# A change to a kernel

A Trainium2 kernel in raw Bass. Each change is traced through the code before it is run; then its result is given, and at the end why.

## The inputs

From the reference program:

~~~python
kernel_name = 'mk_flamingo_gated_d2_seqx_r4_4aa9a5'
~~~

The reference program's inputs, by name, type and shape:

~~~text
x: float32 [16, 256, 256]
ctx_768: float32 [16, 256, 192]
mask_BxS2_bk0: bool [16, 256]
g_xattn: float32 [2]
g_ffn: float32 [2]
L0_xattn_ln_x_g: float32 [192]
L0_xattn_ln_x_b: float32 [192]
L0_xattn_ln_l_g: float32 [256]
L0_xattn_ln_l_b: float32 [256]
L0_xattn_qn_g: float32 [64]
L0_xattn_kn_g: float32 [64]
L0_xattn_Wq: float32 [256, 256]
L0_xattn_Wkv: float32 [512, 192]
L0_xattn_Wlkv: float32 [512, 256]
L0_xattn_Wo: float32 [256, 256]
L0_xattn_bo: float32 [256]
L0_ffn_Wg: float32 [8, 256]
L0_ffn_W1: float32 [8, 352, 256]
L0_ffn_W2: float32 [8, 352, 256]
L0_ffn_W3: float32 [8, 256, 352]
L0_ffn_Ws1: float32 [352, 256]
L0_ffn_Ws2: float32 [352, 256]
L0_ffn_Ws3: float32 [256, 352]
L1_xattn_Wq: float32 [256, 256]
L1_xattn_bq: float32 [256]
L1_xattn_Wk: float32 [192, 256]
L1_xattn_bk: float32 [256]
L1_xattn_Wv: float32 [192, 256]
L1_xattn_bv: float32 [256]
L1_ffn_w_red: float32 [256, 16]
L1_ffn_wg: float32 [8, 16]
L1_ffn_W1: float32 [8, 256, 512]
L1_ffn_b1: float32 [8, 512]
L1_ffn_W2: float32 [8, 512, 256]
L1_ffn_b2: float32 [8, 256]
~~~

## The kernel

This version passes the check below. Parts that the changes do not touch are left out, as marked.

~~~python
import itertools
import numpy as np
import concourse.bass as bass
from concourse import mybir
from contextlib import ExitStack
F32 = mybir.dt.float32
F16 = mybir.dt.float16
I32 = mybir.dt.int32
U8 = mybir.dt.uint8
ALU = mybir.AluOpType
ACT = mybir.ActivationFunctionType
AX = mybir.AxisListType
ds = bass.ds
P = 128
B, S, C = 16, 256, 256
DC = 192
H, D = 4, 64
T = S // P
KC = C // P
NT = B * T
NTOK = B * S
E = 8
# ... lines 23 to 27 left out
REG = NTOK + P
SHARED = E * REG
DUMMY0 = SHARED + NTOK
DUMMY1 = E * REG
# ... lines 32 to 35 left out
TOKEN, NUMBER, SCALE, W1 = C, 2 * C, 2 * C + 1, 2 * C + 2
EPS = 1e-5
BIG = 1e30
class Chain:
    def __init__(self, eng, sem, base=0):
        self.eng, self.sem, self.base, self.n = eng, sem, base, 0
    def link(self, ins):
        self.mark(ins)
        self.wait()
    def mark(self, ins):
        self.n += 1
        ins.then_inc(self.sem, 1)
    def wait(self):
        self.eng.wait_ge(self.sem, self.base + self.n)
# ... lines 50 to 56 left out
def program(nc, a, out):
    root = ExitStack()
    with root:
        def sb(name, shape, dt=F32, ctx=root):
            return ctx.enter_context(nc.sbuf_tensor(name, shape, dt))
        def sem(name, ctx=root):
            return ctx.enter_context(nc.semaphore(name))
# ... lines 64 to 72 stand in the diff
        g["triu"] = sb("strictly_upper", [P, P], F16)
        g["headsel"] = sb("head_select", [P, 2])
# ... lines 75 to 78 left out
        g["gate"] = sb("tanh_gates", [P, 4])
# ... lines 80 to 83 left out
        g["RUN1"] = sb("running1", [P, E])
        g["tabrow"] = sb("tile_rows", [1, TILES0], I32)
# ... lines 86 to 91 stand in the diff
            g["w13l"] = sb("w13_low", [P, KC * (E + 1) * 2 * F0], F16, l0)
            g["w2h"] = sb("w2_high", [P, 3 * (E + 1) * C], F16, l0)
            g["w2l"] = sb("w2_low", [P, 3 * (E + 1) * C], F16, l0)
# ... lines 95 to 111 left out
def phase_constants(nc, a, g):
    with ExitStack() as c:
        sem = lambda n: phase_semaphore(nc, g, n)
        filled, chosen, gates_in, gates_done = sem("c_filled"), sem("c_chosen"), sem("c_gates_in"), sem("c_gates_done")
        graw = c.enter_context(nc.sbuf_tensor("gates_raw", [P, 4], F32))
        with nc.Block() as block:
            @block.sync
            def _(sp):
                sp.dma_start(graw[:, 0:2], a["g_xattn"].rearrange("(o n) -> o n", o=1).to_broadcast([P, 2])).then_inc(gates_in, 16)
                sp.dma_start(graw[:, 2:4], a["g_ffn"].rearrange("(o n) -> o n", o=1).to_broadcast([P, 2])).then_inc(gates_in, 16)
# ... lines 122 to 150 left out
class Weights:
    def __init__(self, nc, g, a, c):
        self.g, self.parts, self.F, self.EW = g, 2 * (E + 1), 2 * F0, E + 1
# ... lines 154 to 158 left out
        sem = lambda n: phase_semaphore(nc, g, f"w0_{n}")
        self.landed = [sem(f"landed{p}") for p in range(2)]
# ... lines 161 to 165 left out
        for _, rows, chunk, place in self.second[q]:
            yield self.stage2[q][0:rows, place * C:(place + 1) * C], rows, C, self.high2, self.low2, chunk * self.EW * C + expert * (C // 2)
    def load(self, sp, j, q):
        sp.wait_ge(self.low_done, count(j - 1))
        sp.dma_start(self.stage1[q][:], self.first_rows[ds(j * P, P), :]).then_inc(self.landed[q], 16)
        for row, rows, _, place in self.second[q]:
            sp.dma_start(self.stage2[q][0:rows, place * C:(place + 1) * C],
                         self.second_rows[ds((j - q) * (F0 // 2) + row, rows), :]).then_inc(self.landed[q], 16)
# ... lines 174 to 177 left out
        for stage, rows, width, high, _, at in self.pieces(j, q):
# ... lines 179 to 182 left out
        for stage, rows, width, high, low, at in self.pieces(j, q):
            ins = v.scalar_tensor_tensor(low[0:rows, ds(at, width)], stage, WSCALE, high[0:rows, ds(at, width)], ALU.mult, ALU.subtract)
        ins.then_inc(self.low_done, 1)
class NextWeights:
# ... lines 187 to 192 left out
        sem = lambda n: phase_semaphore(nc, g, f"w1_{n}")
        self.landed = [sem(f"landed{p}") for p in range(4)]
# ... lines 195 to 199 left out
    def load(self, sp, i, q):
        if not isinstance(i, int) or i >= 4:
            sp.wait_ge(self.low_done, i - 2)
        if q < 2:
            rows = self.first_rows[ds((i - q) * (P // 4), P), q * C:(q + 1) * C]
        else:
            rows = self.second_rows[ds((i - q) * (P // 2) + (q - 2) * P, P), :]
        sp.dma_start(self.stage[q][:], rows).then_inc(self.landed[q], 16)
# ... lines 208 to 212 left out
    def low(self, v, i, q):
        high, low, at = self.place(i, q)
        v.wait_ge(self.high_done, i + 1)
        v.scalar_tensor_tensor(low[:, ds(at, C)], self.stage[q][:], WSCALE, high[:, ds(at, C)], ALU.mult, ALU.subtract).then_inc(self.low_done, 1)
def count(value):
    return max(value, 0) if isinstance(value, int) else value
def within(i, n):
    return not isinstance(i, int) or 0 <= i < n
def over_batches(eng, first, step, last=B - 3, peeled=4):
# ... lines 222 to 229 left out
class Route:
    def __init__(self, nc, g, c, tag, K, SL, PR, RUN, rows, wg):
        self.nc, self.g, self.K, self.SL, self.PR, self.RUN, self.rows, self.wg = nc, g, K, SL, PR, RUN, rows, wg
        sb = lambda n, s, d=F32: c.enter_context(nc.sbuf_tensor(f"{tag}_{n}", s, d))
        sem = lambda n: phase_semaphore(nc, g, f"{tag}_{n}")
        self.mv = sb("mean_var", [P, T, 2])
        self.st = sb("stats", [P, T, 6])
        self.rstd = sb("rstd", [P, T])
# ... lines 238 to 243 left out
        self.A = sb("assigned", [P, T, E], F16)
        self.d = sb("shifted", [P, T, E + 1])
        self.ex = sb("exps", [P, T, E + 1])
        self.sum = sb("expsum", [P, T])
# ... lines 248 to 259 stand in the diff
        self.cols_ready = sem("cols_ready")
        self.logits_ready = sem("logits_ready")
# ... lines 262 to 268 left out
        self.scattered = [sem(f"scattered{p}") for p in range(2)]
        self.stored = [sem(f"stored{p}") for p in range(2)]
# ... lines 271 to 276 left out
        ch = Chain(pool, self.pool_step, n * 2)
# ... lines 278 to 282 left out
    def vector_stats(self, v, n, x):
        ch = Chain(v, self.stat_step, n * T)
        v.sem_inc(self.g["carried_v"], 1)
        for t in range(T):
            ch.mark(v.bn_stats(self.st[:, t, :], x[:, t, :]))
        ch.wait()
        v.sem_inc(self.g["carried_v"], 1)
# ... lines 290 to 308 stand in the diff
        act.wait_ge(self.z_turned, n + 1)
        act.activation(self.zT[:], bank, ACT.Copy).then_inc(self.cols_ready, 1)
    def pe_logits(self, pe, n, bank):
# ... lines 312 to 316 left out
    def pe_prefix(self, pe, n, bank):
# ... lines 318 to 323 left out
        pe.matmul(bank[:, 2, :], g["ones"][:], self.A[:, 1, :], start=False, stop=True).then_inc(self.prefix_ready, 1)
# ... lines 325 to 328 left out
        ch = Chain(v, self.step, n * self.steps)
        bc = lambda x: x.unsqueeze(2).to_broadcast([P, T, E])
        def link(ins):
            ch.mark(ins)
            if beside:
                beside(ch.n - 1)
            ch.wait()
# ... lines 336 to 358 left out
    def vector_slots(self, v, n, p, prefix, beside=None):
        ch = Chain(v, self.step, n * self.steps)
        ch.n = self.chosen_steps
        links = itertools.count()
        def link(ins):
            ch.mark(ins)
            if beside:
                beside(next(links))
            ch.wait()
        v.wait_ge(self.exp_ready, n + 1)
# ... lines 369 to 376 stand in the diff
            ch.mark(v.tensor_tensor(self.PR[:, ds(n * T, T), 1], self.sum[:], self.ex[:, :, E], ALU.mult))
        v.wait_ge(self.prefix_ready, n + 1)
        link(v.tensor_tensor(self.pos[:], prefix[:, 0:T, :], self.RUN[:].unsqueeze(1).to_broadcast([P, T, E]), ALU.add))
        ch.mark(v.tensor_tensor(self.RUN[:], self.RUN[:], prefix[:, T, :], ALU.add))
# ... lines 381 to 389 left out
        assert ch.n == self.steps, ch.n
    def act_tokens(self, act, n, p):
# ... lines 392 to 407 stand in the diff
            if shared:
                eng.wait_ge(self.stored[p], (B // 2) * 16)
class Table:
    def __init__(self, nc, g, c, layer, space):
        self.g, self.layer = g, layer
        self.RUN, self.routed, self.dummy, self.rows = ((g["RUN0"], ROUTED0, DUMMY0, g["z0"]), (g["RUN1"], ROUTED1, DUMMY1, g["z1"]))[layer]
        self.tiles = tiles = TILES0 if layer == 0 else ROUTED1
        self.E1 = E1 = E + 1
        sem = lambda n: phase_semaphore(nc, g, f"t{layer}_{n}")
# ... lines 417 to 424 left out
        self.after, self.part, self.more = take(self.routed, E1), take(self.routed, E1), take(E, NT)
        self.tiota, self.tf, self.jiota, self.jf = take(tiles, dt=I32), take(tiles), take(NT, dt=I32), take(NT)
        self.cnt, self.nt, self.before, self.base, self.steps = take(E), take(E), take(E1), take(E1), take(E1)
        self.row, self.ex, self.runi = take(tiles), take(tiles), take(E, dt=I32)
        self.iotas, self.numbered, self.step, self.run_ready, self.padded = (sem(x) for x in ("iotas", "numbered", "step", "run_ready", "padded"))
    def pool_iotas(self, pool):
        pool.iota(self.jiota, pattern=[[P, NT]], base=0, channel_multiplier=0).then_inc(self.iotas, 1)
        pool.iota(self.tiota, pattern=[[1, self.tiles]], base=0, channel_multiplier=0).then_inc(self.iotas, 1)
    def vector_numbers(self, v):
# ... lines 434 to 438 left out
        v.memset(self.base[:, E:self.E1], float(self.dummy)).then_inc(self.numbered, 1)
    def vector_table(self, v):
        RUN, g, tiles, routed, E1, dummy = self.RUN, self.g, self.tiles, self.routed, self.E1, self.dummy
        tf, jf, cnt, more, nt, before, base, steps = self.tf, self.jf, self.cnt, self.more, self.nt, self.before, self.base, self.steps
        after, part, row, ex = self.after, self.part, self.row, self.ex
        ch = Chain(v, self.step)
# ... lines 445 to 467 left out
        ch.mark(v.tensor_copy(g["tabrow"][:, 0:tiles], row[0:1, :]))
        ch.link(v.tensor_copy(g["tabexp"][:, 0:tiles], ex[0:1, :]))
    def pad(self, eng, experts):
# ... lines 471 to 477 stand in the diff
    NS1 = DC - P
    with ExitStack() as c:
        sb = lambda n, s, d=F32: c.enter_context(nc.sbuf_tensor(f"a0_{n}", s, d))
        pb = lambda n: c.enter_context(nc.psum_tensor(f"a0_{n}", [P, 512], F32))
        sem = lambda n: phase_semaphore(nc, g, f"a0_{n}")
        halves = lambda n, shape: [sb(f"{n}_{x}", shape, F16) for x in ("high", "low")]
# ... lines 484 to 490 left out
        bo = sb("bo", [P, C])
        cin = [sb(f"ctx_in{p}", [P, T, DC]) for p in range(2)]
        st, mv, r1, r2 = sb("stats", [P, 4, 6]), sb("mean_var", [P, 4, 2]), sb("rstd", [P, 4]), sb("rstd2", [P, 2])
# ... lines 494 to 504 left out
        kTs = [halves(f"k_cols{p}", [P, 2, 2 * S]) for p in range(2)]
        va = [sb(f"v_ones{p}", [P, 4, H, D + 1]) for p in range(2)]
        pm = [sb(f"probs{i}", [P, 4, S]) for i in range(2)]
        rs = sb("o_rsum", [P, T, H])
# ... lines 509 to 515 stand in the diff
        TA, TB = pb("tail_cols"), pb("tail_rows")
        SC = [pb("scores0"), pb("scores1")]
        O = [pb("out0"), pb("out1")]
        rt = Route(nc, g, c, "r0", 2, g["SL0"], g["PR0"], g["RUN0"], g["z0"], wg)
        weights, table, dummies_padded = Weights(nc, g, a, c), Table(nc, g, c, 0, [x[:].rearrange("p j s -> p (j s)") for x in (pm[0], pm[1], ksq)]), sem("dummies_padded")
        consts_in, consts_ready, const_step = sem("consts_in"), sem("consts_ready"), sem("const_step")
        landed = [sem(f"landed{p}") for p in range(2)]
        s1_stats, s1_rstd, s1_norm, s1_turned, s1_cols = (sem(f"s1_{x}") for x in ("stats", "rstd", "norm", "turned", "cols"))
# ... lines 524 to 528 left out
        s2_on, s2_turned, s2_cols, s2_wo, s2_read = (sem(f"s2_{x}") for x in ("on", "turned", "cols", "wo", "read"))
# ... lines 530 to 542 left out
        with nc.Block() as block:
            @block.sync
            def _(sp):
                def load(m, p):
                    sp.wait_ge(landed[p], count((m - p) * 16))
                    sp.dma_start(g["XR"][:, ds(m * T, T), :], a["x"][ds(m * S, S), :].rearrange("(t p) c -> p t c", p=P)).then_inc(landed[p], 16)
# ... lines 549 to 556 stand in the diff
                    if isinstance(n, int) and n == 2:
                        pad_dummies(sp, g, g["z0"], DUMMY0, dummies_padded)
# ... lines 559 to 568 stand in the diff
                rt.finish(sp, True)
                sp.wait_ge(dummies_padded, 16 * E)
            @block.gpsimd
            def _(pool):
                def rstd(m):
# ... lines 574 to 597 left out
                def step(n, q):
# ... lines 599 to 608 left out
                    if isinstance(n, int) and n == B + 1:
                        pool.wait_ge(pv, 8 * B)
# ... lines 611 to 616 stand in the diff
                act.wait_ge(consts_in, n_consts)
                for w, halved in split:
                    act.activation(halved[0], w, ACT.Copy, scale=WSCALE).then_inc(w_high, 1)
# ... lines 620 to 630 left out
                def front_lat_high(m):
                    act.wait_ge(s1_cols, 2 * m + 1)
                    act.activation(lTs[0][:], lT[:], ACT.Copy).then_inc(s1_high, 1)
# ... lines 634 to 638 left out
                def front_q_tokens(m):
                    act.wait_ge(s1_qn, count(m))
                    act.wait_ge(proj_ready, 4 * m + 1)
                    act.activation(qs[:].rearrange("p h d -> p (h d)"), RB[0][:], ACT.Copy, scale=1.0 / WSCALE).then_inc(freed_act, 1)
                def front_k(m, p, i):
# ... lines 644 to 648 left out
                    act.activation(kTs[p][0][:, i, :], RB[1 - i][:], ACT.Copy, scale=1.0 / WSCALE).then_inc(freed_act, 1)
# ... lines 650 to 668 left out
                def step(n, q):
                    core, front, tail = within(n, B), within(n + 1, B), within(n - 1, B)
# ... lines 671 to 699 left out
                        exps_of(n, q, 6)
                    if tail:
# ... lines 702 to 707 stand in the diff
                        front_q(n + 1, 1 - q)
                    if within(n + 2, B):
# ... lines 710 to 713 left out
            def _(v):
                def split_weights():
                    for i, (w, halved) in enumerate(split):
                        v.wait_ge(w_high, i + 1)
                        v.scalar_tensor_tensor(halved[1], w, WSCALE, halved[0], ALU.mult, ALU.subtract).then_inc(w_low, 1)
# ... lines 719 to 721 left out
                    ch.link(v.tensor_scalar(gate64[:], g["gate"][:, 0:1], 1.0 / WSCALE, None, ALU.mult))
# ... lines 723 to 729 left out
                    ch.link(v.tensor_scalar(bo[:], bo[:], g["gate"][:, 0:1], None, ALU.mult))
# ... lines 731 to 735 left out
                def pre_stats(m, p, i):
                    if i == 0:
                        chains["front"] = Chain(v, d0, m * D0)
                        v.wait_ge(landed[p], (m - p) * 16 + 32)
# ... lines 740 to 759 left out
                        ins = v.tensor_scalar(xn[:, i - 2, :], XRTile(g["XR"], m)[:, i - 2, :], mv[:, i - 2, 0:1], r1[:, i - 2:i - 1], ALU.subtract, ALU.mult)
# ... lines 761 to 809 left out
                def tail_on(m):
                    chains["tail"].wait()
                    v.wait_ge(s2_turned, count(m))
                    for t in range(T):
                        ins = v.tensor_tensor(on[:, t, :].rearrange("p (h d) -> p h d", h=H), ov[t][:, :, 0:D],
                                              rs[:, t, :].unsqueeze(2).to_broadcast([P, H, D]), ALU.mult)
                    ins.then_inc(s2_on, 1)
                def tail_x1(m):
# ... lines 818 to 826 stand in the diff
                    front, tail = within(n + 1, B), within(n - 1, B)
                    m = n - 1
# ... lines 829 to 856 left out
                    if tail:
                        tail_x1(m)
# ... lines 859 to 865 stand in the diff
                    if within(n - 2, B):
                        rt.vector_slots(v, n - 2, q, TB[:, 128:128 + (T + 1) * E].rearrange("p (t e) -> p t e", t=T + 1), beside_slots)
# ... lines 868 to 888 left out
            def _(pe):
                pe.wait_ge(consts_in, n_consts)
                ident = g["ident"]
# ... lines 892 to 912 left out
                def project_k(m, i):
                    bank = RB[1 - i]
# ... lines 915 to 997 left out
                def step(n, q):
                    core, front, tail = within(n, B), within(n + 1, B), within(n - 1, B)
# ... lines 1000 to 1037 left out
                        products(n, q, 4)
                    if front:
                        project_v_ctx(f)
# ... lines 1041 to 1047 stand in the diff
                        project_v_lat_key_sums(f)
                    if core:
                        score(n, q, 7)
# ... lines 1051 to 1056 left out
                    if tail:
                        pe.wait_ge(rt.prefix_read, count(m))
# ... lines 1059 to 1064 left out
class XRTile:
    def __init__(self, xr, n):
        self.xr, self.n = xr, n
    def __getitem__(self, k):
        _, t, _ = k
# ... lines 1070 to 1076 stand in the diff
        self.register = [eng.alloc_register(f"{name}{z}") for z in range(4)]
        self.looping, self.loaded = False, {}
    def at(self, i):
        return self.table[0:1, ds(i, 1)]
# ... lines 1081 to 1098 left out
def over_tiles(eng, step, n, experts=None, next_weights=None):
# ... lines 1100 to 1122 left out
def phase_experts(nc, a, g, layer, out=None):
    if layer == 0:
        tiles, F, zd, yd, EW = TILES0, F0, g["z0"], g["y0"], E + 1
        wh, wl, uh, ul, NF = g["w13h"], g["w13l"], g["w2h"], g["w2l"], 2
        chunks = F0_CHUNKS
    else:
        tiles, F, zd, yd, EW = ROUTED1, F1, g["z1"], None, E
        wh, wl, uh, ul, NF = g["v1h"], g["v1l"], g["v2h"], g["v2l"], 1
        chunks = [(k * P, P) for k in range(F1 // P)]
    NCH = len(chunks)
    HW = NCH * P
    rows = zd.shape[0]
    with ExitStack() as c:
        sb = lambda n, s, d=F32: c.enter_context(nc.sbuf_tensor(f"e{layer}_{n}", s, d))
        pb = lambda n: c.enter_context(nc.psum_tensor(f"e{layer}_{n}", [P, 512], F32))
# ... lines 1138 to 1159 stand in the diff
        next_weights = NextWeights(nc, g, a, c) if layer == 0 else None
        FIRST, AHEAD = NextWeights.FIRST, NextWeights.AHEAD
        def next_piece(s, ahead, filling):
            return layer == 0 and filling and within(s - FIRST + ahead, NextWeights.PIECES)
# ... lines 1164 to 1166 left out
        with nc.Block() as block:
            @block.sync
            def _(sp):
                def step(s, q, filling):
# ... lines 1171 to 1183 stand in the diff
                        sp.dma_start(yd[ds(i * P, P), :], ys[p][:]).then_inc(stored[p], 16)
                    if next_piece(s, AHEAD, filling):
                        next_weights.load(sp, s - FIRST + AHEAD, (q + AHEAD) % 4)
                over_tiles(sp, step, tiles, None, next_weights)
                for p in range(NY):
                    sp.wait_ge(stored[p], 16 * len(range(p, tiles, NY)))
            @block.gpsimd
            def _(pool):
                def step(s, q, filling):
                    i, p = s - 2, (q - 2) % NY
                    if within(i, tiles):
                        pool.wait_ge(y_out, i + 1)
                        pool.sem_inc(g["carried"], 1)
                        pool.indirect_dma_start(out, bass.IndirectOffsetOnAxis(ap=number[p][:], axis=0), ys[p][:], None,
                                                bounds_check=NTOK - 1, oob_is_err=False).then_inc(stored[p], 16)
                if layer == 1:
                    over_tiles(pool, step, tiles)
            @block.tensor
            def _(pe):
# ... lines 1203 to 1229 stand in the diff
                        pe.wait_ge(hidden_done, i + 1)
                        for n, (o, m) in enumerate(chunks):
                            ins = pe.transpose(HT[p % NH][0:m, n * P:(n + 1) * P], hs[p][:, o:o + m], g["ident"][:])
                        ins.then_inc(h_turned, 1)
                    i, p = s - 2, q % 2
                    if within(i, tiles):
# ... lines 1236 to 1238 left out
                        for n, (o, m) in enumerate(chunks):
                            off = e * C + n * EW * C if layer == 0 else e * (NCH * C) + n * C
                            for x, w in ((hh, uh), (hh, ul), (hl, uh)):
                                ins = pe.matmul(Y[p][:, 0:C], x[p][0:m, n, :], w[0:m, ds(off, C)],
                                                start=(n == 0 and x is hh and w is uh), stop=(n == NCH - 1 and x is hl))
                        ins.then_inc(y_done, 1)
                over_tiles(pe, step, tiles, experts, next_weights)
# ... lines 1246 to 1256 stand in the diff
                            act.wait_ge(hidden_done, count(i))
                            act.wait_ge(first_done, i + 1)
                            act.activation(act_out[:], GU[p][0][:, 0:F], ACT.Silu, scale=1.0 / WSCALE).then_inc(act_done, 1)
                        else:
                            act.wait_ge(h_turned, count(i - 1))
                            act.wait_ge(biased, i + 1)
                            act.activation(hs[p][:], act_out[:], ACT.Gelu).then_inc(hidden_done, 1)
                    i, p = s - 1, (q + 1) % 2
                    if within(i, tiles):
                        act.wait_ge(y_done, count(i - 1))
                        act.wait_ge(h_turned, i + 1)
                        act.activation(hh[p][:].rearrange("p k s -> p (k s)"), HT[p % NH][:, 0:HW], ACT.Copy).then_inc(hhigh, 1)
                    i, p = s - 2, q % 2
                    if within(i, tiles) and layer == 0:
                        act.wait_ge(stored[p], count((i - p) * 8))
                        act.wait_ge(y_done, i + 1)
                        act.activation(ys[p][:], Y[p][:, 0:C], ACT.Copy, scale=1.0 / WSCALE).then_inc(y_out, 1)
# ... lines 1274 to 1277 left out
            def _(v):
# ... lines 1279 to 1289 left out
                for bank in HT:
                    v.memset(bank[:], 0.0).then_inc(blank, 1)
                experts = experts_on(v)
                def step(s, q, filling):
# ... lines 1294 to 1296 left out
                    if within(i, tiles) and layer == 1:
                        e = experts.of(0)
                        v.wait_ge(hidden_done, count(i))
                        v.wait_ge(first_done, i + 1)
# ... lines 1301 to 1311 stand in the diff
                        v.wait_ge(act_done, i + 1)
                        v.scalar_tensor_tensor(hs[p][:], GU[p][1][:, 0:F], 1.0 / WSCALE, act_out[:], ALU.mult, ALU.mult).then_inc(hidden_done, 1)
                    i, p = s - 1, (q + 1) % 2
                    if within(i, tiles):
                        v.wait_ge(y_done, count(i - 1))
                        v.wait_ge(hhigh, i + 1)
                        v.tensor_tensor(hl[p][:].rearrange("p k s -> p (k s)"), HT[p % NH][:, 0:HW], hh[p][:].rearrange("p k s -> p (k s)"), ALU.subtract).then_inc(hlow, 1)
                    i, p = s - 2, q % 2
                    if within(i, tiles) and layer == 1:
# ... lines 1321 to 1323 left out
                        v.wait_ge(stored[y], count((i - y) * (16 // NY)))
                        v.wait_ge(y_out, count(i - 1))
                        v.wait_ge(tokens_landed[y], (i - y) * (16 // NZ) + 16)
                        v.wait_ge(y_done, i + 1)
                        v.scalar_tensor_tensor(yb[p][:], Y[p][:, 0:C], 1.0 / WSCALE, g["b2"][:, ds(e * C, C)], ALU.mult, ALU.add).then_inc(y_biased, 1)
                        v.tensor_copy(number[y][:], token[:, NUMBER - TOKEN:NUMBER - TOKEN + 1])
                        v.wait_ge(y_biased, i + 1)
                        v.scalar_tensor_tensor(ys[y][:], yb[p][:], token[:, SCALE - TOKEN:SCALE - TOKEN + 1], token[:, 0:C], ALU.mult, ALU.add).then_inc(y_out, 1)
# ... lines 1332 to 1334 left out
def gather(pool, idx, k, t, rows, dst, done):
    pool.indirect_dma_start(dst, None, rows, bass.IndirectOffsetOnAxis(ap=idx[:, k, t:t + 1], axis=0)).then_inc(done, 16)
def phase_attn1(nc, a, g):
    with ExitStack() as c:
        sb = lambda n, s, d=F32: c.enter_context(nc.sbuf_tensor(f"a1_{n}", s, d))
        pb = lambda n: c.enter_context(nc.psum_tensor(f"a1_{n}", [P, 512], F32))
        sem = lambda n: phase_semaphore(nc, g, f"a1_{n}")
# ... lines 1342 to 1354 left out
        st, mv, r1 = sb("stats", [P, T, 6]), sb("mean_var", [P, T, 2]), sb("rstd", [P, T])
# ... lines 1356 to 1364 left out
        SC, PT, O, R = pb("scores"), pb("prob_turn"), pb("out"), pb("route")
        rt = Route(nc, g, c, "r1", 1, None, None, g["RUN1"], g["z1"], wg)
# ... lines 1367 to 1384 left out
        with nc.Block() as block:
# ... lines 1386 to 1413 left out
            def _(pool):
# ... lines 1415 to 1421 left out
                def rstd(m):
# ... lines 1423 to 1428 left out
                def step(n, q):
# ... lines 1430 to 1436 left out
                    if within(n + 2, B):
                        rstd(n + 2)
                    if isinstance(n, int) and n == B + 1:
# ... lines 1440 to 1445 stand in the diff
                act.wait_ge(consts_in, n_consts)
                def joint_weights():
                    act.wait_ge(joined, 1)
                    act.activation(wqk[:].rearrange("p k d -> p (k d)"), WB[:, 0:KC * (DC + 1)], ACT.Copy).then_inc(joint_ready, 1)
# ... lines 1450 to 1467 left out
                def copy_v(m, p):
                    act.wait_ge(pv, count(m - 1))
                    act.wait_ge(proj_ready, 2 * m + 2)
                    act.activation(vt[p][:].rearrange("p t c -> p (t c)"), BT[:], ACT.Copy).then_inc(v_tokens, 1)
# ... lines 1472 to 1477 left out
                def prob_columns(n):
                    act.wait_ge(pv, count(n))
                    act.wait_ge(p_turned, n + 1)
                    act.activation(pT[:].rearrange("p j s -> p (j s)"), PT[:], ACT.Copy).then_inc(p_cols, 1)
                def step(n, q):
                    core, front, tail = within(n, B), within(n + 1, B), within(n - 1, B)
# ... lines 1484 to 1492 left out
                        prob_columns(n)
                    if within(n - 2, B):
# ... lines 1495 to 1500 stand in the diff
                over_batches(act, -1, step)
                table.pad(act, range(1, E, 2))
            @block.vector
            def _(v):
# ... lines 1505 to 1527 left out
                def slots(m, p):
                    v.wait_ge(gathered[p], count((m - p) * 32))
                    v.tensor_copy(pr[p][:], g["PR0"][:, ds(m * T, T), :])
                    v.tensor_copy(idx[p][:].rearrange("p k t -> p t k"), g["SL0"][:, ds(m * T, T), :]).then_inc(slots_ready, 1)
                def x2_step(m, p, i):
                    xr = g["XR"][:, ds(m * T, T), :]
# ... lines 1534 to 1543 left out
                        ch.mark(v.scalar_tensor_tensor(xr, ysh[p][:], g["gate"][:, 2:3], xr, ALU.mult, ALU.add))
# ... lines 1545 to 1571 left out
                    ch.link(v.tensor_scalar(rs[:], rs[:], g["gate"][:, 1:2], None, ALU.mult))
                def x3(m):
# ... lines 1574 to 1576 left out
                    xr = XRTile(g["XR"], m)
# ... lines 1578 to 1582 left out
                def step(n, q):
                    core, front, tail = within(n, B), within(n + 1, B), within(n - 1, B)
# ... lines 1585 to 1592 left out
                    elif within(n + 2, B):
                        for i in range(D1):
                            x2_step(n + 2, q, i)
# ... lines 1596 to 1602 stand in the diff
                        table.vector_numbers(v)
                    if within(n - 2, B):
                        rt.vector_slots(v, n - 2, q, R[:, 128:128 + (T + 1) * E].rearrange("p (t e) -> p t e", t=T + 1))
# ... lines 1606 to 1616 left out
            def _(pe):
                ident = g["ident"]
# ... lines 1619 to 1629 left out
                def router():
                    pe.wait_ge(consts_ready, 1)
                    pe.transpose(R[0:16, 0:E], wg1[:], ident[0:E, 0:E]).then_inc(wg_turned, 1)
# ... lines 1633 to 1681 left out
                def step(n, q):
                    core, front, tail = within(n, B), within(n + 1, B), within(n - 1, B)
# ... lines 1684 to 1693 left out
                    if within(n - 2, B):
                        pe.wait_ge(rt.idx_ready, count(n - 2))
# ... lines 1696 to 1701 left out
                        project_v(n + 1, 1 - q)
                    if within(n - 2, B):
# ... lines 1704 to 1710 stand in the diff
def lay_out(inputs):
    i = {k: np.asarray(v) for k, v in inputs.items()}
# ... lines 1713 to 1746 left out
~~~

## The check

Each version is built for the chip and then run in the instruction-level simulator with its race detector on. The run must end, and the outputs must be finite and agree with the reference within bounds. A version can fail by a data race, a semaphore race, a deadlock, NaN or inf, wrong values, a read of memory that it has not written, or a refusal by the build. The simulator fills memory that was never written with NaN and refuses most reads of bytes that still belong to an earlier tile.

## Change 1, to the kernel above

~~~diff
--- before.py
+++ after.py
@@ -64,9 +64,9 @@
         def dram(name, shape, dt=F32):
             return nc.dram_tensor(name, shape, dt, kind="Internal").ap()
         g = {"semaphores": []}
-        g["z0"] = dram("z0_rows", (DUMMY0 + E * P, C))
+        g["z0"] = dram("z0_rows", (DUMMY0 + E * P, 2 * C), F16)
         g["y0"] = dram("y0_rows", (TILES0 * P, C))
-        g["z1"] = dram("z1_rows", (DUMMY1 + E * P, W1))
+        g["z1"] = dram("z1_rows", (DUMMY1 + E * P, 2 * W1), F16)
         g["XR"] = sb("residual", [P, NT, C])
         g["ident"] = sb("ident", [P, P])
         g["ones"] = sb("ones", [P, P], F16)
@@ -86,6 +86,7 @@
         g["tabexp"] = sb("tile_experts", [1, TILES0], I32)
         g["carried"], g["carried_v"], g["carried_a"] = sem("carried_pool"), sem("carried_dve"), sem("carried_act")
         g["padding"] = sb("padding_rows", [P, W1])
+        g["padding16"] = g["padding"][:].bitcast(F16)
         with ExitStack() as l1, ExitStack() as l0:
             right = lambda name, shape, dt: l1.enter_context(nc.sbuf_tensor(name, shape, dt, side="right"))
             g["w13h"] = sb("w13_high", [P, KC * (E + 1) * 2 * F0], F16, l0)
@@ -248,12 +249,16 @@
         self.pos = sb("position", [P, T, E])
         self.slf = sb("slot_f", [P, T, K])
         self.idx = [sb(f"slot_idx{p}", [P, K, T], I32) for p in range(2)]
-        self.z = [sb(f"z_tokens{p}", [P, T, rows.shape[1]]) for p in range(2)]
+        self.z = sb("z_tokens", [P, T, C])
+        self.zrow = [sb(f"z_halves{p}", [P, T, rows.shape[1] // 2]) for p in range(2)]
+        halves = lambda p: [self.zrow[p][:, t, 0:C].bitcast(F16) for t in range(T)]
+        self.zhalf = [halves(p) for p in range(2)]
         self.zT = sb("z_cols", [P, KC, S])
         self.stats_ready = sem("stats_ready")
         self.rstd_ready = sem("rstd_ready")
         self.z_ready = sem("z_ready")
         self.z_turned = sem("z_turned")
+        self.z_high, self.z_low = sem("z_high"), sem("z_low")
         if K == 1:
             self.number = sb("token_numbers", [P, T])
             self.tokens_copied = sem("tokens_copied")
@@ -290,19 +295,31 @@
         for t in range(T):
             ins = v.bn_aggr(self.mv[:, t, :], self.st[:, t, :])
         ins.then_inc(self.stats_ready, 1)
-    def vector_z(self, v, n, p, x, shared):
+    def vector_z(self, v, n, x):
         v.wait_ge(self.rstd_ready, n + 1)
-        v.wait_ge(self.scattered[p], count((n - p) * (8 * self.K * T)))
+        v.wait_ge(self.z_turned, count(n))
+        v.wait_ge(self.z_low, count(n))
+        for t in range(T):
+            ins = v.tensor_scalar(self.z[:, t, :], x[:, t, :], self.mv[:, t, 0:1], self.rstd[:, t:t + 1], ALU.subtract, ALU.mult)
+        ins.then_inc(self.z_ready, 1)
+    def act_z_high(self, act, n, p, shared):
+        act.wait_ge(self.scattered[p], count((n - p) * (8 * self.K * T)))
         if shared:
-            v.wait_ge(self.stored[p], count((n - p) * 8))
+            act.wait_ge(self.stored[p], count((n - p) * 8))
+        act.wait_ge(self.z_ready, n + 1)
         for t in range(T):
-            ins = v.tensor_scalar(self.z[p][:, t, 0:C], x[:, t, :], self.mv[:, t, 0:1], self.rstd[:, t:t + 1], ALU.subtract, ALU.mult)
-        ins.then_inc(self.z_ready, 1)
-    def pe_turn(self, pe, n, p, bank):
+            ins = act.activation(self.zhalf[p][t][:, 0:C], self.z[:, t, :], ACT.Copy)
+        ins.then_inc(self.z_high, 1)
+    def pool_z_low(self, pool, n, p):
+        pool.wait_ge(self.z_high, n + 1)
+        for t in range(T):
+            ins = pool.tensor_tensor(self.zhalf[p][t][:, C:2 * C], self.z[:, t, :], self.zhalf[p][t][:, 0:C], ALU.subtract)
+        ins.then_inc(self.z_low, 1)
+    def pe_turn(self, pe, n, bank):
         pe.wait_ge(self.z_ready, n + 1)
         for k in range(KC):
             for t in range(T):
-                ins = pe.transpose(bank[:, k, t * P:(t + 1) * P], self.z[p][:, t, k * P:(k + 1) * P], self.g["ident"][:])
+                ins = pe.transpose(bank[:, k, t * P:(t + 1) * P], self.z[:, t, k * P:(k + 1) * P], self.g["ident"][:])
         ins.then_inc(self.z_turned, 1)
     def act_cols(self, act, n, bank):
         act.wait_ge(self.logits_ready, count(n))
@@ -369,8 +386,9 @@
         link(v.tensor_reduce(self.sum[:], self.ex[:, :, 0:E], AX.X, ALU.add))
         link(v.reciprocal(self.sum[:], self.sum[:]))
         if self.K == 1:
-            ch.mark(v.tensor_scalar(self.z[p][:, :, SCALE], self.sum[:], self.g["gate"][:, 3:4], None, ALU.mult))
-            ch.mark(v.tensor_copy(self.z[p][:, :, NUMBER], self.number[:]))
+            v.wait_ge(self.z_high, n + 1)
+            ch.mark(v.tensor_scalar(self.zrow[p][:, :, SCALE], self.sum[:], self.g["gate"][:, 3:4], None, ALU.mult))
+            ch.mark(v.tensor_copy(self.zrow[p][:, :, NUMBER], self.number[:]))
             ch.mark(v.tensor_scalar(self.number[:], self.number[:], float(S), None, ALU.add))
         else:
             ch.mark(v.tensor_copy(self.PR[:, ds(n * T, T), 0], self.sum[:]))
@@ -392,16 +410,17 @@
         act.wait_ge(self.scattered[p], count((n - p) * (8 * T)))
         act.wait_ge(self.stats_ready, n + 1)
         act.sem_inc(self.g["carried_a"], 1)
-        act.activation(self.z[p][:, :, TOKEN:TOKEN + C], self.g["XR"][:, ds(n * T, T), :], ACT.Copy).then_inc(self.tokens_copied, 1)
+        act.activation(self.zrow[p][:, :, TOKEN:TOKEN + C], self.g["XR"][:, ds(n * T, T), :], ACT.Copy).then_inc(self.tokens_copied, 1)
     def pool_scatter(self, pool, n, p):
         if self.K == 1:
             pool.wait_ge(self.tokens_copied, n + 1)
+        pool.wait_ge(self.z_low, n + 1)
         pool.wait_ge(self.idx_ready, n + 1)
         pool.sem_inc(self.g["carried"], 1)
         for k in range(self.K):
             for t in range(T):
                 pool.indirect_dma_start(self.rows, bass.IndirectOffsetOnAxis(ap=self.idx[p][:, k, t:t + 1], axis=0),
-                                        self.z[p][:, t, :], None).then_inc(self.scattered[p], 16)
+                                        self.zrow[p][:, t, :].bitcast(F16), None).then_inc(self.scattered[p], 16)
     def finish(self, eng, shared):
         for p in range(2):
             eng.wait_ge(self.scattered[p], (B // 2) * self.K * T * 16)
@@ -471,7 +490,7 @@
         eng.wait_ge(self.run_ready, 1)
         for e in experts:
             r = eng.value_load(self.runi[0:1, e:e + 1], min_val=e * REG, max_val=e * REG + NTOK)
-            eng.dma_start(self.rows[ds(r, P), :], self.g["padding"][:, 0:self.rows.shape[1]]).then_inc(self.padded, 16)
+            eng.dma_start(self.rows[ds(r, P), :], self.g["padding16"][:, 0:self.rows.shape[1]]).then_inc(self.padded, 16)
     def finish(self, eng):
         eng.wait_ge(self.padded, 16 * E)
 def phase_attn0(nc, a, g):
@@ -509,7 +528,6 @@
         on = sb("o_norm", [P, T, C])
         onTs = halves("o_cols", [P, KC, S])
         gate64 = sb("gate_over_64", [P, 1])
-        xo = sb("x_mid", [P, T, C])
         wq, wo = qn[:].rearrange("p t c -> p (t c)").rearrange("p (k c) -> p k c", k=KC), on[:].rearrange("p t c -> p (t c)").rearrange("p (k c) -> p k c", k=KC)
         wl, wc = (x[:].rearrange("p j s -> p (j s)").rearrange("p (k c) -> p k c", k=KC) for x in pm)
         RB = [pb("front0"), pb("front1")]
@@ -549,8 +567,8 @@
                     sp.wait_ge(s1_norm, count(m - 1))
                     sp.dma_start(cin[p][:], a["ctx"][ds(m * S, S), :].rearrange("(t p) c -> p t c", p=P)).then_inc(landed[p], 16)
                 def store(m, p):
-                    sp.wait_ge(rt.z_ready, m + 1)
-                    sp.dma_start(g["z0"][ds(m * S + SHARED, S), :].rearrange("(t p) c -> p t c", p=P), rt.z[p][:]).then_inc(rt.stored[p], 16)
+                    sp.wait_ge(rt.z_low, m + 1)
+                    sp.dma_start(g["z0"][ds(m * S + SHARED, S), :].rearrange("(t p) c -> p t c", p=P), rt.zrow[p][:].bitcast(F16)).then_inc(rt.stored[p], 16)
                 def step(n, q):
                     if within(n + 3, B):
                         load(n + 3, 1 - q)
@@ -559,10 +577,10 @@
                     if isinstance(n, int) and n == -3:
                         for dst, src in loads:
                             sp.dma_start(dst, src).then_inc(consts_in, 16)
+                    if within(n + 3, weights.parts):
+                        weights.load(sp, n + 3, 1 - q)
                     if within(n - 1, B):
                         store(n - 1, 1 - q)
-                    if within(n + 3, weights.parts):
-                        weights.load(sp, n + 3, 1 - q)
                 over_batches(sp, -3, step, B - 4)
                 table.pad(sp, range(0, E, 2))
                 table.finish(sp)
@@ -611,6 +629,8 @@
                         table.pool_iotas(pool)
                     if within(n - 2, B):
                         rt.pool_scatter(pool, n - 2, q)
+                    if within(n - 1, B):
+                        rt.pool_z_low(pool, n - 1, 1 - q)
                 over_batches(pool, -2, step)
             @block.scalar
             def _(act):
@@ -702,6 +722,8 @@
                         rt.act_cols(act, n - 1, TA[:].rearrange("p (k s) -> p k s", k=KC))
                     if core:
                         exps_of(n, q, 7)
+                    if tail:
+                        rt.act_z_high(act, n - 1, 1 - q, True)
                     if isinstance(n, int) and n == -1:
                         act.wait_ge(consts_ready, 1)
                     if front:
@@ -818,9 +840,9 @@
                     ch = chains["tail"]
                     xr = g["XR"][:, ds(m * T, T), :]
                     v.wait_ge(s2_wo, m + 1)
-                    ch.link(v.scalar_tensor_tensor(xo[:], TB[:].rearrange("p (t c) -> p t c", t=T), gate64[:, 0:1], xr, ALU.mult, ALU.add))
+                    ch.link(v.scalar_tensor_tensor(xr, TB[:].rearrange("p (t c) -> p t c", t=T), gate64[:, 0:1], xr, ALU.mult, ALU.add))
                     v.sem_inc(s2_read, 1)
-                    ch.link(v.tensor_tensor(xr, xo[:], bo[:].unsqueeze(1).to_broadcast([P, T, C]), ALU.add))
+                    ch.link(v.tensor_tensor(xr, xr, bo[:].unsqueeze(1).to_broadcast([P, T, C]), ALU.add))
                     assert ch.n == D2, ch.n
                     rt.vector_stats(v, m, XRTile(g["XR"], m))
                 def step(n, q):
@@ -859,7 +881,7 @@
                     if front:
                         front_k_low(n + 1, 1 - q, 0)
                     if tail:
-                        rt.vector_z(v, m, 1 - q, XRTile(g["XR"], m), True)
+                        rt.vector_z(v, m, XRTile(g["XR"], m))
                     def beside_slots(i):
                         if within(n + 2, B) and i < 4:
                             pre_norm(n + 2, q, i)
@@ -1041,7 +1063,7 @@
                     if core:
                         score(n, q, 6)
                     if tail:
-                        rt.pe_turn(pe, m, 1 - q, TA[:].rearrange("p (k s) -> p k s", k=KC))
+                        rt.pe_turn(pe, m, TA[:].rearrange("p (k s) -> p k s", k=KC))
                     if core:
                         products(n, q, 5)
                     if front:
@@ -1070,7 +1092,7 @@
         return self.xr[:, ds(self.n * T + t, 1), :].rearrange("p o c -> p (o c)")
 def pad_dummies(sp, g, rows, dummy, done):
     for d in range(E):
-        sp.dma_start(rows[dummy + d * P:dummy + (d + 1) * P, :], g["padding"][:, 0:rows.shape[1]]).then_inc(done, 16)
+        sp.dma_start(rows[dummy + d * P:dummy + (d + 1) * P, :], g["padding16"][:, 0:rows.shape[1]]).then_inc(done, 16)
 class TileExperts:
     def __init__(self, eng, name, table, n, top):
         self.eng, self.table, self.n, self.top = eng, table, n, top
@@ -1138,22 +1160,21 @@
         sem = lambda n: phase_semaphore(nc, g, f"e{layer}_{n}")
         NZ = 4
         NY = 2 if layer == 0 else 4
-        zs = [sb(f"z_rows{p}", [P, C]) for p in range(NZ)]
-        tokens = [sb(f"token_rows{p}", [P, W1 - TOKEN]) for p in range(NZ)]
-        xh = [sb(f"z_high{p}", [P, KC, P], F16) for p in range(2)]
-        xl = [sb(f"z_low{p}", [P, KC, P], F16) for p in range(2)]
+        zT = [sb(f"z_cols{p}", [P, 2 * KC, P], F16) for p in range(NZ)]
+        xh, xl = [z[:, 0:KC, :] for z in zT], [z[:, KC:2 * KC, :] for z in zT]
+        tokens = [sb(f"token_rows{p}", [P, W1 - TOKEN]) for p in range(NZ)] if layer else None
         act_out = sb("act_out", [P, F])
         hs = [sb(f"hidden{p}", [P, F]) for p in range(2)]
         hh = [sb(f"hidden_high{p}", [P, NCH, P], F16) for p in range(2)]
         hl = [sb(f"hidden_low{p}", [P, NCH, P], F16) for p in range(2)]
         ys = [sb(f"y_rows{p}", [P, C]) for p in range(NY)]
         yb, number = [sb(f"y_biased{p}", [P, C]) for p in range(2)], [sb(f"token_numbers{p}", [P, 1], I32) for p in range(NY)]
-        ZT, Y = pb("z_cols"), [pb(f"y{p}") for p in range(2)]
+        Y = [pb(f"y{p}") for p in range(2)]
         NH = 1 if layer == 0 else 2
         HT = [pb(f"hidden_cols{p}") for p in range(NH)]
         GU = [[pb(f"first{f}_{p}") for f in range(NF)] for p in range(2)]
         landed, stored = [sem(f"landed{p}") for p in range(NZ)], [sem(f"stored{p}") for p in range(NY)]
-        turned, zhigh, zlow, first_done, act_done, hidden_done = (sem(x) for x in ("turned", "zhigh", "zlow", "first_done", "act_done", "hidden_done"))
+        first_done, act_done, hidden_done = (sem(x) for x in ("first_done", "act_done", "hidden_done"))
         h_turned, hhigh, hlow, y_done, y_out, blank = (sem(x) for x in ("h_turned", "hhigh", "hlow", "y_done", "y_out", "blank"))
         tokens_landed = [sem(f"tokens_landed{p}") for p in range(NZ)]
         biased, y_biased, slot_step = sem("biased"), sem("y_biased"), sem("slot_step")
@@ -1171,13 +1192,13 @@
                     i, p = s + 3, (q + 3) % NZ
                     if within(i, tiles):
                         r = sp.value_load(g["tabrow"][0:1, ds(i, 1)], min_val=0, max_val=rows - P)
-                        sp.wait_ge(turned, count(i - NZ + 1))
-                        sp.dma_start(zs[p][:], zd[ds(r, P), 0:C]).then_inc(landed[p], 16)
+                        sp.wait_ge(first_done, count(i - NZ + 1))
+                        sp.dma_start_transpose(zT[p][:], zd[ds(r, P), 0:2 * C]).then_inc(landed[p], 16)
                     i, p = s + 1, (q + 1) % NZ
                     if within(i, tiles) and layer == 1:
                         r = sp.value_load(g["tabrow"][0:1, ds(i, 1)], min_val=0, max_val=rows - P)
                         sp.wait_ge(y_out, count(i - NZ + 1))
-                        sp.dma_start(tokens[p][:], zd[ds(r, P), TOKEN:W1]).then_inc(tokens_landed[p], 16)
+                        sp.dma_start(tokens[p][:].bitcast(F16), zd[ds(r, P), 2 * TOKEN:2 * W1]).then_inc(tokens_landed[p], 16)
                     i, p = s - 2, (q + 2) % 2
                     if within(i, tiles) and layer == 0:
                         sp.wait_ge(y_out, i + 1)
@@ -1203,27 +1224,19 @@
                 pe.wait_ge(blank, NH)
                 experts = experts_on(pe)
                 def step(s, q, filling):
-                    i, p = s, q % 2
+                    i, p, z = s, q % 2, q % NZ
                     if within(i, tiles):
                         e = experts.of(0)
                         pe.wait_ge(hidden_done, count(i - 1))
-                        pe.wait_ge(zlow, i + 1)
+                        pe.wait_ge(landed[z], (i - z) * (16 // NZ) + 16)
                         for k in range(KC):
                             for x, w in ((xh, wh), (xh, wl), (xl, wh)):
                                 for f in range(NF):
                                     off = e * (NF * F) + (k * EW * NF * F + f * F) if layer == 0 else e * (KC * F1P) + k * F1P
-                                    ins = pe.matmul(GU[p][f][:, 0:F], x[p][:, k, :], w[:, ds(off, F)],
+                                    ins = pe.matmul(GU[p][f][:, 0:F], x[z][:, k, :], w[:, ds(off, F)],
                                                     start=(k == 0 and x is xh and w is wh), stop=(k == KC - 1 and x is xl))
                         ins.then_inc(first_done, 1)
                     experts.ahead()
-                    i, p = s + 1, (q + 1) % 2
-                    if within(i, tiles):
-                        z = (q + 1) % NZ
-                        pe.wait_ge(landed[z], (i - z) * (16 // NZ) + 16)
-                        pe.wait_ge(zlow, count(i))
-                        for k in range(KC):
-                            ins = pe.transpose(ZT[:, k * P:(k + 1) * P], zs[z][:, k * P:(k + 1) * P], g["ident"][:])
-                        ins.then_inc(turned, 1)
                     i, p = s - 1, (q + 1) % 2
                     if within(i, tiles):
                         pe.wait_ge(hlow, count(i - NH + 1))
@@ -1246,11 +1259,6 @@
             @block.scalar
             def _(act):
                 def step(s, q, filling):
-                    i, p = s + 1, (q + 1) % 2
-                    if within(i, tiles):
-                        act.wait_ge(first_done, count(i - 1))
-                        act.wait_ge(turned, i + 1)
-                        act.activation(xh[p][:].rearrange("p k s -> p (k s)"), ZT[:, 0:KC * P], ACT.Copy).then_inc(zhigh, 1)
                     i, p = s, q % 2
                     if within(i, tiles):
                         if layer == 0:
@@ -1301,11 +1309,6 @@
                         v.scalar_tensor_tensor(act_out[:], GU[p][0][:, 0:F], 1.0 / WSCALE, g["b1"][:, ds(e * F, F)], ALU.mult, ALU.add).then_inc(biased, 1)
                     if layer == 1:
                         experts.ahead()
-                    i, p = s + 1, (q + 1) % 2
-                    if within(i, tiles):
-                        v.wait_ge(first_done, count(i - 1))
-                        v.wait_ge(zhigh, i + 1)
-                        v.tensor_tensor(xl[p][:].rearrange("p k s -> p (k s)"), ZT[:, 0:KC * P], xh[p][:].rearrange("p k s -> p (k s)"), ALU.subtract).then_inc(zlow, 1)
                     i, p = s, q % 2
                     if within(i, tiles) and layer == 0:
                         v.wait_ge(h_turned, count(i - 1))
@@ -1440,6 +1443,8 @@
                         table.pool_iotas(pool)
                     if within(n - 2, B):
                         rt.pool_scatter(pool, n - 2, q)
+                    if within(n - 1, B):
+                        rt.pool_z_low(pool, n - 1, 1 - q)
                 over_batches(pool, -4, step, B - 5)
             @block.scalar
             def _(act):
@@ -1495,6 +1500,7 @@
                         rt.act_exp(act, n - 2)
                     if tail:
                         rt.act_cols(act, n - 1, PT[:].rearrange("p (k s) -> p k s", k=KC))
+                        rt.act_z_high(act, n - 1, 1 - q, False)
                         rt.act_tokens(act, n - 1, 1 - q)
                     if front:
                         copy_v(n + 1, 1 - q)
@@ -1596,7 +1602,7 @@
                     if within(n + 2, B):
                         x2_mean_var()
                     if tail:
-                        rt.vector_z(v, m, 1 - q, XRTile(g["XR"], m), False)
+                        rt.vector_z(v, m, XRTile(g["XR"], m))
                     if core:
                         scales(n)
                     if isinstance(n, int) and n == B + 1:
@@ -1704,7 +1710,7 @@
                         rt.pe_prefix(pe, n - 2, R[:, 128:128 + (T + 1) * E].rearrange("p (t e) -> p t e", t=T + 1))
                     if tail:
                         pe.wait_ge(p_cols, count(min(n + 1, B) if isinstance(n, int) else n + 1))
-                        rt.pe_turn(pe, m, 1 - q, PT[:].rearrange("p (k s) -> p k s", k=KC))
+                        rt.pe_turn(pe, m, PT[:].rearrange("p (k s) -> p k s", k=KC))
                     if core:
                         products(n, q)
                 over_batches(pe, -1, step)
~~~

### Trace

1. The hunks, in order.
- `z0` and `z1` become F16 with twice the columns: 512 and 2·W1 = 1028. `padding16` is a bitcast view.
- `Route`: one `z` [P,T,C], two `zrow` and `zhalf` views, and semaphores `z_high`, `z_low`.
- `vector_z` loses the scatter/store waits. `act_z_high` and `pool_z_low` are new, and `pe_turn` reads the single `z`.
- `vector_slots`, `act_tokens`, `pool_scatter`: `zrow` replaces `z[p]`, with a wait on `z_high` in `vector_slots` and on `z_low` in `pool_scatter`.
- `pad`, `pad_dummies`: F16 padding.
- attn0: `xo` is removed and the residual is updated in place. `store` waits `z_low`, and `weights.load` moves before it.
- experts: `zs`, `ZT`, `xh`/`xl` tiles and `turned`/`zhigh`/`zlow` go. `zT` is filled by `dma_start_transpose`, and `tokens` exists for layer 1 only.
- attn1: the new calls for act and pool, and new signatures.

2. Shapes. Layer 0 `zrow` has 512//2 = 256 fp32 columns, so `zrow[p][:, t, 0:C].bitcast(F16)` holds 512 halves: high at 0:256, low at 256:512. Layer 1 `zrow` has 514 columns. The halves end at byte 1024 and `TOKEN` = 256 starts there, so tokens, `NUMBER` and `SCALE` do not overlap them. The token load takes columns 512:1028, 516 halves, into 258 fp32 viewed as 516. Padding rows cover 512 or 1028 halves of the 514-word tile. All shapes agree.

3. Does the single `z` get overwritten while read? Readers are PE (`z_turned`), act (`z_high`) and pool (`z_low`). `vector_z` for batch n waits `z_turned` ≥ n and `z_low` ≥ n. For n = 0 both are zero; for n = 1 batch 0 must be turned and its low half made. Pool waits `z_high` first, so `z_low` also covers act's read. Closed by `v.wait_ge(self.z_low, count(n))`.

4. Are the `zrow` slots free when rewritten? In layer 0, K·T = 4 scatters of 16 per batch. For n = 2, p = 0, the count is 2·8·4 = 64, exactly batch 0's four scatters; `stored` asks 16, one store. For n = 15, p = 1, they are 448 and 112, seven earlier batches. Act performs these waits before writing high; pool writes low only after `z_high`. Layer 1 `vector_slots` writes `SCALE` and `NUMBER` only after `z_high` ≥ n+1, which act posts after its `scattered` wait. The token copy has its own `scattered` wait. No WAR hole.

5. Are the scatter and store sources complete? `pool_scatter` waits `z_low`, `idx_ready` and, in layer 1, `tokens_copied`. Although Pool issued the subtraction, an explicit completion wait is needed for a DMA, and it is there. `store` waits `z_low` ≥ m+1, which implies high as well. In layer 1 the `NUMBER` and `SCALE` writes precede the chain's end in `vector_slots`; where `idx_ready` is incremented is left out, and that part is unaltered.

6. Can the added waits form a cycle? In step n, pool issues scatter(n−2), then low(n−1). Scatter(n−2) needs vector slots(n−2), late in vector step n. Vector z(n−1) comes earlier in that step and needs low(n−2), made at pool step n−1. That in turn needs slots(n−3), in vector step n−1. Act high(n−1) needs scatter(n−3), issued at pool step n−1, and store(n−3), issued at SP step n−2. Every edge goes to an earlier step or an earlier place in the same step. At n = 1, low(0) needs high(0), with zero counts for slots. At n = 17 the last scatter is for batch 15, and no z remains.

7. Does SP block? Store(n−1) now waits until pool passes scatter(n−2) in step n. Loads of batch n+3 and the weight piece n+3 are issued before it, so the slower store stands behind them. `weights.load(n+3)` needs `low_done` ≥ n+2, pieces through n+1. The vector place of `weights.low` is left out; the store's next consumer is act high(n+1) at step n+2, and the next loads behind the store on SP are those of step n+1, for n+4, so a moderate delay likely does not close a cycle in the printed lines.

8. In-place residual: `scalar_tensor_tensor(xr, TB, gate64, xr)` has identical input and output addresses, then `ch.link` waits before the bias add. One operand is PSUM and one is SBUF. The final value is unchanged, and `xo` has no other printed use.

9. Is the Pool subtraction legal? All operands are SBUF: fp32 `z`, F16 high, F16 output, on the same partitions. The Trainium skill's GPSIMD page gives ordinary elementwise arithmetic in fp32 and bars PSUM. The rounding matches the old `xl = ZT − xh`.

10. Expert transpose. The source is [128 tokens, 512 halves], the destination [128, 4, 128]. Column block k becomes `zT[:, k, :]`: blocks 0,1 are high and 2,3 low, as `xh`, `xl` slice them. The DMA page requires HWDGE, a 2-byte dtype, SBUF destination, partition multiple of 16 and 32-byte alignment. SP, F16, SBUF and 128 satisfy the first four; each `zT` is 1024 bytes, and its base comes from the allocator, not printed. All printed transposes come from SP, so the two-stream corruption warning is not met.

11. Slot timing. Tile 4 reuses slot 0 and waits `first_done` ≥ 1, so tile 0's matmuls have finished; tile i waits i−3. SP step s loads s+3 and needs tile s−1, one PE step back. PE tile 0 waits 16, tile 4 waits 4·4+16 = 32, tile 7 (z = 3) also 32. The counts match one 16 per load. No cycle.

12. Removed blocks. The removed act and vector waits guarded `xh`, `xl`, `ZT` only. `GU[p]` is still protected by `hidden_done` ≥ i−1, `act_out` by `hidden_done`, `hl` and `hh` by `y_done`. `tokens = None` in layer 0 is touched only under `layer == 1`.

13. Space. attn0: before, two z of 2048 plus `xo` 2048; after, `z` 2048 plus two `zrow` 2048. Both are 6144 bytes. Experts shrink. attn1 grows by 2048 bytes per partition; its total cannot be formed. Semaphores: two are added per `Route`, three removed per expert phase.

14. Does viewing fp32 tokens as F16 harm values? Low halves of fp32 words will often be F16 NaN patterns. The scatter and the token load keep F16 on both sides, so they are copies without a cast, and `tokens` is read as fp32. The transposed columns 0:512 contain genuine halves only. A checker that inspects DMA elements by dtype would object; no printed line shows that, so it is a residual risk.

15. No ordering fault or wrong index stands. The riskiest access is the transposed load into a reused `zT`, closed by `sp.wait_ge(first_done, count(i - NZ + 1))` and the `landed[z]` wait on PE. The remaining doubts are transpose operand rules and NaN bit patterns in the F16 view. The forecast is a pass.

Verdict before the run: it passes the check (chance of passing: 66 in 100).

### Result

The version produced NaN or inf.

~~~text
NonfiniteError: r1_z_halves0 has 998 nan elements, 0.7584508754863813%
~~~

## Trying a fix

Step 14's residual risk is this fault: each `r1_z_halves0` scatter reads 128·1028 = 131584 halves. About one in 32 low words of 128·258 fp32 values looks like an F16 NaN, near the 998 reported (0.758%). Copies need fp32 views; only the transpose needs F16.

~~~diff
--- before.py
+++ after.py
@@ -65,7 +65,7 @@
             return nc.dram_tensor(name, shape, dt, kind="Internal").ap()
         g = {"semaphores": []}
-        g["z0"] = dram("z0_rows", (DUMMY0 + E * P, 2 * C), F16)
+        g["z0"] = dram("z0_rows", (DUMMY0 + E * P, C))
         g["y0"] = dram("y0_rows", (TILES0 * P, C))
-        g["z1"] = dram("z1_rows", (DUMMY1 + E * P, 2 * W1), F16)
+        g["z1"] = dram("z1_rows", (DUMMY1 + E * P, W1))
         g["XR"] = sb("residual", [P, NT, C])
         g["ident"] = sb("ident", [P, P])
@@ -87,5 +87,4 @@
         g["carried"], g["carried_v"], g["carried_a"] = sem("carried_pool"), sem("carried_dve"), sem("carried_act")
         g["padding"] = sb("padding_rows", [P, W1])
-        g["padding16"] = g["padding"][:].bitcast(F16)
         with ExitStack() as l1, ExitStack() as l0:
             right = lambda name, shape, dt: l1.enter_context(nc.sbuf_tensor(name, shape, dt, side="right"))
@@ -251,5 +250,5 @@
         self.idx = [sb(f"slot_idx{p}", [P, K, T], I32) for p in range(2)]
         self.z = sb("z_tokens", [P, T, C])
-        self.zrow = [sb(f"z_halves{p}", [P, T, rows.shape[1] // 2]) for p in range(2)]
+        self.zrow = [sb(f"z_halves{p}", [P, T, rows.shape[1]]) for p in range(2)]
         halves = lambda p: [self.zrow[p][:, t, 0:C].bitcast(F16) for t in range(T)]
         self.zhalf = [halves(p) for p in range(2)]
@@ -421,5 +420,5 @@
             for t in range(T):
                 pool.indirect_dma_start(self.rows, bass.IndirectOffsetOnAxis(ap=self.idx[p][:, k, t:t + 1], axis=0),
-                                        self.zrow[p][:, t, :].bitcast(F16), None).then_inc(self.scattered[p], 16)
+                                        self.zrow[p][:, t, :], None).then_inc(self.scattered[p], 16)
     def finish(self, eng, shared):
         for p in range(2):
@@ -491,5 +490,5 @@
         for e in experts:
             r = eng.value_load(self.runi[0:1, e:e + 1], min_val=e * REG, max_val=e * REG + NTOK)
-            eng.dma_start(self.rows[ds(r, P), :], self.g["padding16"][:, 0:self.rows.shape[1]]).then_inc(self.padded, 16)
+            eng.dma_start(self.rows[ds(r, P), :], self.g["padding"][:, 0:self.rows.shape[1]]).then_inc(self.padded, 16)
     def finish(self, eng):
         eng.wait_ge(self.padded, 16 * E)
@@ -569,5 +568,5 @@
                 def store(m, p):
                     sp.wait_ge(rt.z_low, m + 1)
-                    sp.dma_start(g["z0"][ds(m * S + SHARED, S), :].rearrange("(t p) c -> p t c", p=P), rt.zrow[p][:].bitcast(F16)).then_inc(rt.stored[p], 16)
+                    sp.dma_start(g["z0"][ds(m * S + SHARED, S), :].rearrange("(t p) c -> p t c", p=P), rt.zrow[p][:]).then_inc(rt.stored[p], 16)
                 def step(n, q):
                     if within(n + 3, B):
@@ -1093,5 +1092,5 @@
 def pad_dummies(sp, g, rows, dummy, done):
     for d in range(E):
-        sp.dma_start(rows[dummy + d * P:dummy + (d + 1) * P, :], g["padding16"][:, 0:rows.shape[1]]).then_inc(done, 16)
+        sp.dma_start(rows[dummy + d * P:dummy + (d + 1) * P, :], g["padding"][:, 0:rows.shape[1]]).then_inc(done, 16)
 class TileExperts:
     def __init__(self, eng, name, table, n, top):
@@ -1194,10 +1193,10 @@
                         r = sp.value_load(g["tabrow"][0:1, ds(i, 1)], min_val=0, max_val=rows - P)
                         sp.wait_ge(first_done, count(i - NZ + 1))
-                        sp.dma_start_transpose(zT[p][:], zd[ds(r, P), 0:2 * C]).then_inc(landed[p], 16)
+                        sp.dma_start_transpose(zT[p][:], zd.bitcast(F16)[ds(r, P), 0:2 * C]).then_inc(landed[p], 16)
                     i, p = s + 1, (q + 1) % NZ
                     if within(i, tiles) and layer == 1:
                         r = sp.value_load(g["tabrow"][0:1, ds(i, 1)], min_val=0, max_val=rows - P)
                         sp.wait_ge(y_out, count(i - NZ + 1))
-                        sp.dma_start(tokens[p][:].bitcast(F16), zd[ds(r, P), 2 * TOKEN:2 * W1]).then_inc(tokens_landed[p], 16)
+                        sp.dma_start(tokens[p][:], zd[ds(r, P), TOKEN:W1]).then_inc(tokens_landed[p], 16)
                     i, p = s - 2, (q + 2) % 2
                     if within(i, tiles) and layer == 0:
~~~

Real fp32 values are now copied as fp32. A pair of finite halves cannot form an fp32 NaN, since the upper half's exponent would already be all ones in F16. Byte sizes, offsets and semaphore counts stay equal. The new risk is the F16 bitcast of a DRAM access pattern under the transpose; a fault later in layer 1, which the stop hid, is the other. Chance of passing: 77 in 100.

The patched version passed the check.

The run confirms that fp32 copies clear the message and that `zd.bitcast(F16)` is accepted under the transpose; it was not run on a chip. The bytes moved are unchanged, so the patch only quiets the check and gives up just the F16 declarations. Not every copy needs an fp32 view: the token rows of `z0` hold halves alone (the fill of the padding rows is left out), and no run tested an F16 `z0` beside an fp32 `z1`. "128·258" should be 128·257, as `NUMBER`'s low halves cannot read as NaN.

## Why change 1 failed

The rule comes from the stated check, in which NaN fails, and from the message: an F16 operand is judged as F16 numbers. Before the change, `z[p]` and `z1` were both fp32, which protected these rows. On a chip, with F16 on source and destination no cast occurs (the Trainium skill's page "DMA: Bandwidth & Descriptors" ties a cast to differing dtypes), so the same bytes move either way.

The trace in hindsight. Step 14 met the cause and let it go, as a residual risk, because "no printed line shows that". The check's text already lists NaN or inf as a failure, without limiting it to the outputs.

The step also argued from F16 on both sides. That shows that the bytes survive, not that the operand is free of NaN. It gave no count: 32896 low halves at about 1 in 32 make roughly 1000 NaNs in one scatter, a practically certain failure if the operand is inspected.

Step 15 ranked this doubt beside the transpose operand rules, which the patched version also relies on with `dma_start_transpose` and the same `zT`. It named the transposed load the riskiest access, but the access that failed was the F16 view in the scatter, and so its forecast of a pass was wrong.

The recounted totals in steps 4, 11 and 13 (64, 448, 112, 32 and 6144) are right.

To carry over. When a DMA operand holding fp32 data is bitcast to F16, count how many low halves would read as NaN: this checker judges the operand by the dtype of its view, here F16 over a tensor declared fp32, even where the copy preserves every byte. To pass it, read as F16 only the columns that hold real halves.
